# A change to a kernel

A Trainium2 kernel in raw Bass. Each change is traced through the code before it is run; then its result is given, and at the end why.

## The reference

~~~python
import numpy as np
import jax
import jax.numpy as jnp
def _softmax(x, axis=-1):
    return jax.nn.softmax(x, axis=axis)
def _gelu(x):
    return jax.nn.gelu(x, approximate=True)
def _silu(x):
    return jax.nn.silu(x)
def _sigmoid(x):
    return jax.nn.sigmoid(x)
def _layernorm(x, axis=-1, eps=1e-5):
    m = jnp.mean(x, axis=axis, keepdims=True)
    v = jnp.var(x, axis=axis, keepdims=True)
    return (x - m) / jnp.sqrt(v + eps)
def _scatter_add(tgt, idx, src, axis=0):
    return tgt.at[idx].add(src)
def _segment_sum(src, seg, n):
    return jax.ops.segment_sum(src, seg, n)
kernel_name = 'mk_adj_preln_d1_adj_64_278616'
def setup_inputs(seed: int = 0):
    np.random.seed(seed)
    _w = jnp.asarray
    def _rec_inputs():
        import jax
        import jax.numpy as jnp
        _gk = jax.random.key(seed)
        x = -9.806e-05 + 1 * jax.random.normal(jax.random.fold_in(_gk, 1), (4096, 64), jnp.float32)
        _a = jax.random.bernoulli(jax.random.fold_in(_gk, 2), 0.000976562, (4096, 4096))
        _af = _a.astype(jnp.float32)
        adj = _af
        return x, adj
    x, adj = _rec_inputs()
    def _L0_gnn_setup():
        import jax, jax.numpy as jnp
        import numpy as np
        N, D_IN, D_OUT = (8192, 64, 64)
        MAX_NEIGH = 100
        DECAY = 0.5
        key = jax.random.key(seed)
        k1, k2, k3, k4 = jax.random.split(key, 4)
        stdv = 1.0 / np.sqrt(D_OUT)
        inputs = {'input': jax.random.normal(k1, (N, D_IN), dtype=jnp.float32), 'adj': jax.random.randint(k2, (N, N), 0, 2).astype(jnp.float32), 'weight': jax.random.uniform(k3, (D_IN, D_OUT), minval=-stdv, maxval=stdv, dtype=jnp.float32), 'bias': jax.random.uniform(k4, (D_OUT,), minval=-stdv, maxval=stdv, dtype=jnp.float32)}
        return inputs
    _L0_gnn_all = _L0_gnn_setup()
    _L0_gnn_in = {k: v for k, v in _L0_gnn_all.items() if k in ('weight', 'bias', )}
    del _L0_gnn_all
    return {
        "x": x,
        "adj": adj,
        "L0_gnn_weight": _L0_gnn_in["weight"],
        "L0_gnn_bias": _L0_gnn_in["bias"],
    }
def reference(x, adj, L0_gnn_weight, L0_gnn_bias):
    import jax
    import jax.numpy as jnp
    def _L0_gnn_ref(input, adj, weight, bias):
        import jax, jax.numpy as jnp
        import numpy as np
        N, D_IN, D_OUT = (8192, 64, 64)
        MAX_NEIGH = 100
        DECAY = 0.5
        support = input @ weight
        mask = (adj != 0).astype(support.dtype)
        rank = jnp.cumsum(mask, axis=1)
        deg = rank[:, -1:]
        k = jnp.minimum(deg, float(MAX_NEIGH))
        pos = rank - (deg - k)
        w = mask * jnp.where(pos > 0, DECAY ** (k - pos), 0.0)
        out = w @ support + bias
        return out
    h = jnp.maximum(_layernorm(x, axis=-1), 0.0)
    x = x + _L0_gnn_ref(h, adj, L0_gnn_weight, L0_gnn_bias)
    return x
_drawn_inputs = setup_inputs
def setup_inputs(seed=0):
    import zlib
    import numpy as np
    out = dict(_drawn_inputs(seed))
    spreads = {}
    factors = {}
    for name, (base, spread) in spreads.items():
        noise = np.random.default_rng([zlib.crc32(name.encode()), seed]).standard_normal(out[name].shape)
        drawn = base * np.exp(spread * noise) if base else spread * noise
        out[name] = jnp.asarray(drawn.astype(out[name].dtype))
    for name, factor in factors.items():
        out[name] = (out[name] * factor).astype(out[name].dtype)
    return out
~~~

## The kernel

This version passes the check below.

~~~python
from contextlib import ExitStack
import concourse.bass as bass
from concourse import mybir
from concourse.alu_op_type import AluOpType as ALU
P = 128
MAX_NEIGH = 100
EPS = 1e-5
PARTS = 3
def decayed_neighbour_layer(nc, x, adj, weight, bias, out):
    F32, BF16, I16 = mybir.dt.float32, mybir.dt.bfloat16, mybir.dt.int16
    ACT = mybir.ActivationFunctionType
    X = mybir.AxisListType.X
    N, D = x.shape
    BLOCKS = N // P
    TILES = 8
    GROUPS = 2
    GT = TILES // GROUPS
    GR = GT * P
    ROWS = TILES * P
    SUPERS = N // ROWS
    CB = 4
    CC = CB * P
    CHUNKS = BLOCKS // CB
    LB = 8
    LOOPS = BLOCKS // LB
    LEAD = 5
    W3 = PARTS * D
    ONE = 1 << 7
    SHIFT = 127 - MAX_NEIGH
    QB = BLOCKS // 4
    ctx = ExitStack()
    with ctx:
        def sb(name, shape, dt):
            return ctx.enter_context(nc.sbuf_tensor(name, shape, dt))
        def sem(name):
            return ctx.enter_context(nc.semaphore(name))
        adj_sb = sb("adj_sb", [P, 2, TILES, CC], F32)
        nat = sb("nat", [P, 2, TILES, CC], BF16)
        mask_t = sb("mask_t", [P, 2, GROUPS, GR, 2], BF16)
        wts = sb("wts", [P, 2, ROWS], BF16)
        sp = sb("sp", [P, BLOCKS, W3], BF16)
        x_sb = sb("x_sb", [P, BLOCKS, D], F32)
        xb = sb("xb", [P, BLOCKS * D], F32)
        xc = sb("xc", [P, BLOCKS, D], F32)
        h = sb("h", [P, BLOCKS, D], F32)
        h_t = sb("h_t", [D, BLOCKS, P], F32)
        sup = sb("sup", [P, BLOCKS, D], F32)
        red = sb("red", [P, TILES, D], F32)
        out_sb = sb("out_sb", [P, BLOCKS * D], F32)
        stat = sb("stat", [P, 8, BLOCKS], F32)
        bias_sb = sb("bias_sb", [P, D], F32)
        w_sb = sb("w_sb", [D, D], F32)
        ident = sb("ident", [P, P], F32)
        cnt_w = sb("cnt_w", [P, P], BF16)
        car_w = sb("car_w", [P, P], BF16)
        tr_ps = ctx.enter_context(nc.psum_tensor("tr_ps", [P, GROUPS, 512], F32))
        cnt_ps = ctx.enter_context(nc.psum_tensor("cnt_ps", [P, GROUPS, 512], F32))
        acc_ps = ctx.enter_context(nc.psum_tensor("acc_ps", [P, TILES // 2, 512], F32))
        x_landed = sem("x_landed")
        small_landed = sem("small_landed")
        adj_landed = [sem("adj_landed0"), sem("adj_landed1")]
        out_landed = sem("out_landed")
        const_step = sem("const_step")
        const_ready = sem("const_ready")
        pre_dve = sem("pre_dve")
        pre_act = sem("pre_act")
        h_transposed = sem("h_transposed")
        ht_ready = sem("ht_ready")
        sup_product = sem("sup_product")
        hi_ready = sem("hi_ready")
        parts_ready = sem("parts_ready")
        nat_ready = sem("nat_ready")
        tr_done = sem("tr_done")
        mask_ready = sem("mask_ready")
        counted = sem("counted")
        wts_ready = sem("wts_ready")
        carried = sem("carried")
        product_done = sem("product_done")
        acc_read = sem("acc_read")
        out_ready = sem("out_ready")
        block = ctx.enter_context(nc.Block())
        @block.sync
        def _(sp_):
            sp_.dma_start(x_sb[:], x.rearrange("(b p) d -> p b d", p=P)).then_inc(x_landed, 16)
            def load(row0, c):
                rows = adj[bass.ds(row0, ROWS), N - (c + 1) * CC:N - c * CC]
                sp_.dma_start(adj_sb[:, c % 2], rows.rearrange("(t p) c -> p t c", p=P)).then_inc(adj_landed[c % 2], 16)
            with sp_.Fori(0, SUPERS) as s:
                row0 = sp_.snap(s * ROWS)
                for c in range(CHUNKS):
                    sp_.wait_ge(nat_ready, s * (CHUNKS * 4) + c * 4)
                    sp_.nop(nofuse=True)
                    load(row0, c)
            for i in range(2):
                sp_.wait_ge(adj_landed[i], 16 * SUPERS * CHUNKS // 2)
                sp_.sem_inc(adj_landed[i], 16)
        @block.gpsimd
        def _(pool):
            pool.dma_start(w_sb[:], weight).then_inc(small_landed, 16)
            pool.dma_start(bias_sb[:], bias.rearrange("(a d) -> a d", a=1).broadcast_to([P, D])).then_inc(small_landed, 16)
            pool.memset(ident[:], 0.0).then_inc(const_step, 1)
            pool.memset(cnt_w[:], -float(ONE)).then_inc(const_step, 1)
            pool.memset(car_w[:], 0.0).then_inc(const_step, 1)
            pool.wait_ge(const_step, 3)
            pool.affine_select(out=ident[:], in_=ident[:], compare_op=ALU.not_equal, fill=1.0, base=0,
                               pattern=[[-1, P]], channel_multiplier=1).then_inc(const_step, 1)
            pool.affine_select(out=cnt_w[:], in_=cnt_w[:], compare_op=ALU.is_gt, fill=0.0, base=0,
                               pattern=[[-1, P]], channel_multiplier=1).then_inc(const_step, 1)
            pool.affine_select(out=car_w[:], in_=car_w[:], compare_op=ALU.is_gt, fill=-float(ONE), base=0,
                               pattern=[[-1, P]], channel_multiplier=1).then_inc(const_step, 1)
            pool.wait_ge(const_step, 6)
            pool.affine_select(out=cnt_w[:], in_=cnt_w[:], compare_op=ALU.not_equal, fill=float(MAX_NEIGH * ONE), base=0,
                               pattern=[[-1, P]], channel_multiplier=1).then_inc(const_ready, 1)
            pool.affine_select(out=car_w[:], in_=car_w[:], compare_op=ALU.not_equal, fill=-float((MAX_NEIGH + 1) * ONE),
                               base=0, pattern=[[-1, P]], channel_multiplier=1).then_inc(const_ready, 1)
            with pool.Fori(0, SUPERS) as s:
                row0, col0 = pool.snap(s * ROWS), pool.snap(s * (TILES * D))
                pool.wait_ge(out_ready, s + 1)
                pool.nop(nofuse=True)
                pool.dma_start(out[bass.ds(row0, ROWS), :].rearrange("(t p) d -> p t d", p=P),
                               out_sb[:, bass.ds(col0, TILES * D)].rearrange("p (t d) -> p t d", d=D)
                               ).then_inc(out_landed, 16)
            pool.wait_ge(out_landed, 16 * SUPERS)
        @block.scalar
        def _(act):
            act.wait_ge(pre_dve, 3)
            act.activation(h[:], xc[:], ACT.Square).then_inc(pre_act, 1)
            act.wait_ge(pre_dve, 5)
            act.activation(stat[:, 3], stat[:, 2], ACT.Sqrt).then_inc(pre_act, 1)
            for e in range(4):
                for i in range(2):
                    b0 = e * QB + i * 4
                    act.wait_ge(h_transposed, 2 * e + i + 1)
                    act.activation(h_t[:, b0:b0 + 4], acc_ps[0:D, i].rearrange("p (t r) -> p t r", r=P), ACT.Relu
                                   ).then_inc(ht_ready, 1)
                act.wait_ge(sup_product, e + 1)
                act.activation(sp[:, e * QB:(e + 1) * QB, 0:D], acc_ps[:, 2 + e % 2].rearrange("p (b d) -> p b d", d=D),
                               ACT.Copy, scale=float(2 ** SHIFT)).then_inc(hi_ready, 1)
            def encode(n0, t):
                for g in range(GROUPS):
                    act.wait_ge(counted, 2 * n0 + 2 * t + g + 1)
                    if g == 0:
                        act.wait_ge(product_done, n0 + t)
                    act.activation(wts[:, t % 2, g * GR:(g + 1) * GR].bitcast(I16), cnt_ps[:, g], ACT.Relu
                                   ).then_inc(wts_ready, 1)
            with act.Fori(0, SUPERS) as s:
                with act.Fori(0, LOOPS) as q:
                    for t in range(LB):
                        encode(s * BLOCKS + q * LB, t)
        @block.vector
        def _(dve):
            dve.sem_inc(nat_ready, 4)
            def natural(n0, t):
                k, i = t // 4, t % 4
                dve.wait_ge(adj_landed[k % 2], n0 * 2 + 16 * (k // 2 + 1))
                if k >= 1:
                    dve.wait_ge(tr_done, n0 + 4 * k - 4 + i // 2)
                src = adj_sb[:, k % 2, 2 * i:2 * i + 2].rearrange("p t (pr h w) -> p (t pr) h w", h=2, w=P)
                dst = nat[:, k % 2, 2 * i:2 * i + 2].rearrange("p t (pr w h) -> p (t pr) h w", h=2, w=P)
                dve.tensor_scalar(dst, src, 0.0, None, ALU.not_equal).then_inc(nat_ready, 1)
            def evacuate(n0, t):
                p, g = t // 2, t % 2
                dve.wait_ge(tr_done, n0 + t + 2)
                if p >= 1:
                    dve.wait_ge(carried, n0 * 2 + 4 * p - 4 + g)
                dve.tensor_copy(mask_t[:, p % 2, g], tr_ps[:, g].bitcast(BF16).rearrange("p (r h) -> p r h", h=2)
                                ).then_inc(mask_ready, 1)
            dve.wait_ge(x_landed, 16)
            dve.tensor_reduce(stat[:, 0], x_sb[:], X, ALU.add).then_inc(pre_dve, 1)
            dve.wait_ge(pre_dve, 1)
            dve.tensor_scalar(stat[:, 1], stat[:, 0], 1.0 / D, None, ALU.mult).then_inc(pre_dve, 1)
            dve.wait_ge(pre_dve, 2)
            dve.tensor_tensor(xc[:], x_sb[:], bcast(stat[:, 1], D), ALU.subtract).then_inc(pre_dve, 1)
            dve.wait_ge(pre_act, 1)
            dve.tensor_reduce(stat[:, 0], h[:], X, ALU.add).then_inc(pre_dve, 1)
            dve.wait_ge(pre_dve, 4)
            dve.tensor_scalar(stat[:, 2], stat[:, 0], 1.0 / D, EPS, ALU.mult, ALU.add).then_inc(pre_dve, 1)
            dve.wait_ge(pre_act, 2)
            dve.reciprocal(stat[:, 4], stat[:, 3]).then_inc(pre_dve, 1)
            dve.wait_ge(pre_dve, 6)
            dve.tensor_tensor(stat[:, 5], stat[:, 4], stat[:, 4], ALU.mult).then_inc(pre_dve, 1)
            dve.wait_ge(pre_dve, 7)
            dve.tensor_tensor(stat[:, 6], stat[:, 5], stat[:, 2], ALU.mult).then_inc(pre_dve, 1)
            dve.wait_ge(pre_dve, 8)
            dve.tensor_scalar(stat[:, 5], stat[:, 6], -0.5, 1.5, ALU.mult, ALU.add).then_inc(pre_dve, 1)
            dve.wait_ge(pre_dve, 9)
            dve.tensor_tensor(stat[:, 7], stat[:, 5], stat[:, 4], ALU.mult).then_inc(pre_dve, 1)
            dve.wait_ge(pre_dve, 10)
            dve.tensor_tensor(h[:], xc[:], bcast(stat[:, 7], D), ALU.mult).then_inc(pre_dve, 1)
            for t in range(LEAD):
                natural(0, t)
            dve.wait_ge(small_landed, 32)
            dve.tensor_tensor(xb[:].rearrange("p (b d) -> p b d", d=D), x_sb[:], bcast_mid(bias_sb[:], BLOCKS), ALU.add)
            for e in range(4):
                blk = slice(e * QB, (e + 1) * QB)
                dve.wait_ge(hi_ready, e + 1)
                dve.tensor_scalar(sup[:, blk], acc_ps[:, 2 + e % 2].rearrange("p (b d) -> p b d", d=D),
                                  float(2 ** SHIFT), None, ALU.mult).then_inc(parts_ready, 1)
                dve.wait_ge(parts_ready, 4 * e + 1)
                dve.tensor_tensor(sup[:, blk], sup[:, blk], sp[:, blk, 0:D], ALU.subtract).then_inc(parts_ready, 1)
                dve.wait_ge(parts_ready, 4 * e + 2)
                dve.tensor_copy(sp[:, blk, D:2 * D], sup[:, blk]).then_inc(parts_ready, 1)
                dve.wait_ge(parts_ready, 4 * e + 3)
                dve.tensor_tensor(sp[:, blk, 2 * D:W3], sup[:, blk], sp[:, blk, D:2 * D], ALU.subtract
                                  ).then_inc(parts_ready, 1)
            for t in range(2):
                evacuate(0, t)
            with dve.Fori(0, SUPERS) as s:
                with dve.Fori(0, LOOPS) as q:
                    for t in range(LB):
                        natural(s * BLOCKS + q * LB, t + LEAD)
                        evacuate(s * BLOCKS + q * LB, t + 2)
                cols = bass.ds(dve.snap(s * (TILES * D)), TILES * D)
                dve.wait_ge(product_done, s * BLOCKS + BLOCKS + 1)
                dve.wait_ge(out_ready, s)
                for a in range(TILES // 2):
                    dve.tensor_reduce(red[:, 2 * a:2 * a + 2],
                                      acc_ps[:, a, 0:2 * W3].rearrange("p (t k d) -> p t d k", t=2, d=D),
                                      X, ALU.add).then_inc(acc_read, 1)
                dve.wait_ge(acc_read, s * (TILES // 2) + TILES // 2)
                dve.tensor_tensor(out_sb[:, cols], red[:].rearrange("p t d -> p (t d)"), xb[:, cols], ALU.add
                                  ).then_inc(out_ready, 1)
        @block.tensor
        def _(pe):
            pe.sem_inc(tr_done, 1)
            pe.sem_inc(carried, 1)
            pe.sem_inc(product_done, 1)
            pe.wait_ge(pre_dve, 11)
            pe.wait_ge(const_ready, 2)
            pe.wait_ge(small_landed, 32)
            for e in range(4):
                for i in range(2):
                    if e:
                        pe.wait_ge(ht_ready, 2 * e + i - 1)
                    for t in range(4):
                        last = pe.transpose(acc_ps[0:D, i, t * P:(t + 1) * P], h[:, BLOCKS - 1 - (e * QB + i * 4 + t)], ident[:])
                    last.then_inc(h_transposed, 1)
                pe.wait_ge(ht_ready, 2 * e + 2)
                if e >= 2:
                    pe.wait_ge(hi_ready, e - 1)
                    pe.wait_ge(parts_ready, 4 * (e - 2) + 1)
                for t in range(QB):
                    last = pe.matmul(acc_ps[:, 2 + e % 2, t * D:(t + 1) * D], h_t[:, e * QB + t], w_sb[:],
                                     start=True, stop=True)
                last.then_inc(sup_product, 1)
            def transpose(n0, t):
                k, pr, g = t // 4, 1 - t // 2 % 2, t % 2
                pe.wait_ge(nat_ready, n0 + 4 * k + 2 * g + 6)
                if t >= 2:
                    pe.wait_ge(mask_ready, n0 + t - 1)
                for i in range(GT):
                    words = nat[:, k % 2, g * GT + i, pr * 2 * P:(pr + 1) * 2 * P].bitcast(F32)
                    last = pe.transpose(tr_ps[:, g, i * P:(i + 1) * P], words, ident[:])
                last.then_inc(tr_done, 1)
            def masks(t, g):
                return mask_t[:, t // 2 % 2, g, :, 1 - t % 2]
            def count(n0, t, first):
                for g in range(GROUPS):
                    pe.wait_ge(mask_ready, n0 + 2 * (t // 2) + g + 1)
                    pe.matmul(cnt_ps[:, g], cnt_w[:], masks(t, g), start=first, stop=True,
                              skip_group_check=True).then_inc(counted, 1)
            def carry(n0, t):
                for g in range(GROUPS):
                    pe.wait_ge(wts_ready, 2 * n0 + 2 * t + g + 1)
                    pe.matmul(cnt_ps[:, g], car_w[:], masks(t, g), start=False, stop=True,
                              skip_group_check=True).then_inc(carried, 1)
            def product(o, t, first):
                for i in range(TILES):
                    rhs = sp[:, o].rearrange("p a n -> p (a n)") if not isinstance(o, int) else sp[:, o]
                    last = pe.matmul(acc_ps[:, i // 2, (i % 2) * W3:(i % 2 + 1) * W3],
                                     wts[:, t % 2, i * P:(i + 1) * P], rhs,
                                     start=first and i % 2 == 0, stop=True, skip_group_check=True)
                last.then_inc(product_done, 1)
                return last
            for t in range(2):
                transpose(0, t)
            pe.wait_ge(parts_ready, 16)
            with pe.Fori(0, SUPERS) as s:
                for t in range(LB):
                    n0 = s * BLOCKS
                    count(n0, t, t == 0)
                    transpose(n0, t + 2)
                    if t == 1:
                        pe.wait_ge(acc_read, s * (TILES // 2))
                    if t:
                        product(t - 1, t - 1, t == 1)
                    carry(n0, t)
                with pe.Fori(1, LOOPS) as q:
                    n0 = s * BLOCKS + q * LB
                    for t in range(LB):
                        count(n0, t, False)
                        transpose(n0, t + 2)
                        product(bass.ds(q * LB + (t - 1), 1), t - 1, False)
                        carry(n0, t)
                product(BLOCKS - 1, BLOCKS - 1, False)
def bcast(ap, n):
    return ap.unsqueeze(2).broadcast_to([ap.shape[0], ap.shape[1], n])
def bcast_mid(ap, n):
    return ap.unsqueeze(1).broadcast_to([ap.shape[0], n, ap.shape[1]])
_INS = ["x", "adj", "L0_gnn_weight", "L0_gnn_bias"]
def kernel(**inputs):
    import numpy as np
    import concourse.bacc as bacc
    from concourse.bass_utils import run_bass_kernel_spmd as run
    nc = bacc.Bacc("TRN2", target_bir_lowering=False, num_devices=1)
    arrays, args = {}, []
    for name in _INS:
        a = np.ascontiguousarray(inputs[name])
        arrays[f"in_{name}"] = a
        args.append(nc.dram_tensor(f"in_{name}", a.shape, mybir.dt.from_np(a.dtype), kind="ExternalInput").ap())
    args.append(nc.dram_tensor("out_x", inputs["x"].shape, mybir.dt.float32, kind="ExternalOutput").ap())
    decayed_neighbour_layer(nc, *args)
    return run(nc, [arrays], core_ids=[0]).results[0]["out_x"]
~~~

## The check

Each version is built for the chip and then run in the instruction-level simulator with its race detector on. The run must end, and the outputs must be finite and agree with the reference within bounds. A version can fail by a data race, a semaphore race, a deadlock, NaN or inf, wrong values, a read of memory that it has not written, or a refusal by the build. The simulator fills memory that was never written with NaN and refuses most reads of bytes that still belong to an earlier tile. The race detector takes semaphore waits and drains, with what follows from them, as order. Queue order serves between TensorE's matmuls and transposes, except in the row-tile case below; on another engine it does not order a compute instruction's write after an earlier compute instruction's read, whatever the distance. It also counts as data races, when nothing orders them, two engines on one PSUM bank and 32-partition quadrant, reads included; two matmuls from different row tiles of one tiling mode into one bank and quadrant; and two Pool instructions in which different Q7 cores both read or both write the same 16 partitions, the cores being counted from each operand's start partition. A wait on an engine's compute instruction covers its earlier compute instructions. Most reads of SBUF or PSUM bytes last written under another tensor's name are refused, padding included.

## Change 1, to the kernel above

~~~diff
--- before.py
+++ after.py
@@ -11,111 +11,143 @@
     ACT = mybir.ActivationFunctionType
     X = mybir.AxisListType.X
     N, D = x.shape
-    BLOCKS = N // P
     TILES = 8
     GROUPS = 2
     GT = TILES // GROUPS
     GR = GT * P
     ROWS = TILES * P
     SUPERS = N // ROWS
+    BC = P - 1
+    BLOCKS = N // BC
+    TAIL = N - BLOCKS * BC
     CB = 4
-    CC = CB * P
     CHUNKS = BLOCKS // CB
-    LB = 8
+    CW = TAIL + CB * BC
+    LB = 2 * CB
     LOOPS = BLOCKS // LB
-    LEAD = 5
+    ALL = BLOCKS + 1
+    STEPS = GROUPS * ALL
     W3 = PARTS * D
     ONE = 1 << 7
+    FULL = MAX_NEIGH * ONE
     SHIFT = 127 - MAX_NEIGH
-    QB = BLOCKS // 4
+    XT = N // P
+    SETS = [(b, min(8, ALL - b)) for b in range(0, ALL, 8)]
+    assert TAIL == 32 and BLOCKS % LB == 0
     ctx = ExitStack()
     with ctx:
         def sb(name, shape, dt):
             return ctx.enter_context(nc.sbuf_tensor(name, shape, dt))
         def sem(name):
             return ctx.enter_context(nc.semaphore(name))
-        adj_sb = sb("adj_sb", [P, 2, TILES, CC], F32)
-        nat = sb("nat", [P, 2, TILES, CC], BF16)
-        mask_t = sb("mask_t", [P, 2, GROUPS, GR, 2], BF16)
+        adj_sb = sb("adj_sb", [P, 2, TILES, CW], F32)
+        mask_t = sb("mask_t", [P, 2, ROWS], BF16)
+        mask_tail = sb("mask_tail", [P, ROWS], BF16)
         wts = sb("wts", [P, 2, ROWS], BF16)
-        sp = sb("sp", [P, BLOCKS, W3], BF16)
-        x_sb = sb("x_sb", [P, BLOCKS, D], F32)
-        xb = sb("xb", [P, BLOCKS * D], F32)
-        xc = sb("xc", [P, BLOCKS, D], F32)
-        h = sb("h", [P, BLOCKS, D], F32)
-        h_t = sb("h_t", [D, BLOCKS, P], F32)
-        sup = sb("sup", [P, BLOCKS, D], F32)
+        wts_tail = sb("wts_tail", [P, ROWS], BF16)
+        sp = sb("sp", [P, ALL, W3], BF16)
+        xs = sb("xs", [P, ALL, D], F32)
+        xb = sb("xb", [P, XT * D], F32)
+        xc = sb("xc", [P, ALL, D], F32)
+        h = sb("h", [P, ALL, D], F32)
+        h_t = sb("h_t", [D, ALL, P], F32)
+        sup = sb("sup", [P, ALL, D], F32)
         red = sb("red", [P, TILES, D], F32)
-        out_sb = sb("out_sb", [P, BLOCKS * D], F32)
-        stat = sb("stat", [P, 8, BLOCKS], F32)
+        out_sb = sb("out_sb", [P, XT * D], F32)
+        stat = sb("stat", [P, 8, ALL], F32)
         bias_sb = sb("bias_sb", [P, D], F32)
         w_sb = sb("w_sb", [D, D], F32)
         ident = sb("ident", [P, P], F32)
+        ident_h = sb("ident_h", [P, P], BF16)
         cnt_w = sb("cnt_w", [P, P], BF16)
-        car_w = sb("car_w", [P, P], BF16)
-        tr_ps = ctx.enter_context(nc.psum_tensor("tr_ps", [P, GROUPS, 512], F32))
+        cnt_tail = sb("cnt_tail", [P, P], BF16)
+        tr_ps = [ctx.enter_context(nc.psum_tensor(f"tr_ps{g}", [P, 1024], BF16)) for g in range(GROUPS)]
         cnt_ps = ctx.enter_context(nc.psum_tensor("cnt_ps", [P, GROUPS, 512], F32))
         acc_ps = ctx.enter_context(nc.psum_tensor("acc_ps", [P, TILES // 2, 512], F32))
+        x_zeroed = sem("x_zeroed")
         x_landed = sem("x_landed")
+        x_tail_landed = sem("x_tail_landed")
         small_landed = sem("small_landed")
         adj_landed = [sem("adj_landed0"), sem("adj_landed1")]
         out_landed = sem("out_landed")
         const_step = sem("const_step")
         const_ready = sem("const_ready")
-        pre_dve = sem("pre_dve")
-        pre_act = sem("pre_act")
+        norm_step = sem("norm_step")
+        norm_act = sem("norm_act")
         h_transposed = sem("h_transposed")
         ht_ready = sem("ht_ready")
         sup_product = sem("sup_product")
         hi_ready = sem("hi_ready")
-        parts_ready = sem("parts_ready")
-        nat_ready = sem("nat_ready")
+        parts_step = sem("parts_step")
         tr_done = sem("tr_done")
         mask_ready = sem("mask_ready")
+        carry_ready = sem("carry_ready")
         counted = sem("counted")
         wts_ready = sem("wts_ready")
-        carried = sem("carried")
         product_done = sem("product_done")
         acc_read = sem("acc_read")
         out_ready = sem("out_ready")
         block = ctx.enter_context(nc.Block())
         @block.sync
         def _(sp_):
-            sp_.dma_start(x_sb[:], x.rearrange("(b p) d -> p b d", p=P)).then_inc(x_landed, 16)
-            def load(row0, c):
-                rows = adj[bass.ds(row0, ROWS), N - (c + 1) * CC:N - c * CC]
-                sp_.dma_start(adj_sb[:, c % 2], rows.rearrange("(t p) c -> p t c", p=P)).then_inc(adj_landed[c % 2], 16)
+            by_block = x[TAIL:N, :].rearrange("(b p) d -> p b d", p=BC)
+            for p0, p1 in ((0, 112), (112, BC)):
+                sp_.dma_start(xs[1 + p0:1 + p1, 0:BLOCKS], by_block[p0:p1]).then_inc(x_landed, 16)
+            sp_.wait_ge(x_zeroed, 2)
+            sp_.dma_start(xs[0:TAIL, BLOCKS], x[0:TAIL, :]).then_inc(x_tail_landed, 16)
             with sp_.Fori(0, SUPERS) as s:
                 row0 = sp_.snap(s * ROWS)
                 for c in range(CHUNKS):
-                    sp_.wait_ge(nat_ready, s * (CHUNKS * 4) + c * 4)
+                    if c == 1:
+                        free = STEPS
+                    else:
+                        free = (STEPS if c else 0) + GROUPS * CB * ((c - 2) % CHUNKS + 1)
+                    sp_.wait_ge(tr_done, s * STEPS + free)
                     sp_.nop(nofuse=True)
-                    load(row0, c)
-            for i in range(2):
-                sp_.wait_ge(adj_landed[i], 16 * SUPERS * CHUNKS // 2)
-                sp_.sem_inc(adj_landed[i], 16)
+                    hi = N - c * CB * BC
+                    lo = 0 if c == CHUNKS - 1 else hi - CB * BC - 1
+                    rows = adj[bass.ds(row0, ROWS), lo:hi]
+                    sp_.dma_start(adj_sb[:, c % 2, :, CW - (hi - lo):CW], rows.rearrange("(t p) c -> p t c", p=P)
+                                  ).then_inc(adj_landed[c % 2], 16)
+            sp_.wait_ge(adj_landed[0], 16 * SUPERS * CHUNKS // 2)
+            sp_.sem_inc(adj_landed[0], 16)
         @block.gpsimd
         def _(pool):
+            pool.memset(xs[:, BLOCKS], 0.0).then_inc(x_zeroed, 1)
+            pool.memset(xs[0:1, 0:BLOCKS], 0.0).then_inc(x_zeroed, 1)
             pool.dma_start(w_sb[:], weight).then_inc(small_landed, 16)
             pool.dma_start(bias_sb[:], bias.rearrange("(a d) -> a d", a=1).broadcast_to([P, D])).then_inc(small_landed, 16)
-            pool.memset(ident[:], 0.0).then_inc(const_step, 1)
-            pool.memset(cnt_w[:], -float(ONE)).then_inc(const_step, 1)
-            pool.memset(car_w[:], 0.0).then_inc(const_step, 1)
-            pool.wait_ge(const_step, 3)
-            pool.affine_select(out=ident[:], in_=ident[:], compare_op=ALU.not_equal, fill=1.0, base=0,
-                               pattern=[[-1, P]], channel_multiplier=1).then_inc(const_step, 1)
-            pool.affine_select(out=cnt_w[:], in_=cnt_w[:], compare_op=ALU.is_gt, fill=0.0, base=0,
-                               pattern=[[-1, P]], channel_multiplier=1).then_inc(const_step, 1)
-            pool.affine_select(out=car_w[:], in_=car_w[:], compare_op=ALU.is_gt, fill=-float(ONE), base=0,
-                               pattern=[[-1, P]], channel_multiplier=1).then_inc(const_step, 1)
-            pool.wait_ge(const_step, 6)
-            pool.affine_select(out=cnt_w[:], in_=cnt_w[:], compare_op=ALU.not_equal, fill=float(MAX_NEIGH * ONE), base=0,
-                               pattern=[[-1, P]], channel_multiplier=1).then_inc(const_ready, 1)
-            pool.affine_select(out=car_w[:], in_=car_w[:], compare_op=ALU.not_equal, fill=-float((MAX_NEIGH + 1) * ONE),
-                               base=0, pattern=[[-1, P]], channel_multiplier=1).then_inc(const_ready, 1)
+            pool.dma_start(xb[:].rearrange("p (t d) -> p t d", d=D), x.rearrange("(t p) d -> p t d", p=P)
+                           ).then_inc(small_landed, 16)
+            steps = [0]
+            def const(instruction):
+                instruction.then_inc(const_step, 1)
+                steps[0] += 1
+                pool.wait_ge(const_step, steps[0])
+            def diagonal(tile, op, fill, base=0):
+                n = tile.shape[1]
+                const(pool.affine_select(out=tile, in_=tile, compare_op=op, fill=fill, base=base,
+                                         pattern=[[-1, n]], channel_multiplier=1))
+            const(pool.memset(ident[:], 0.0))
+            diagonal(ident[:], ALU.not_equal, 1.0)
+            const(pool.memset(ident_h[:], 0.0))
+            diagonal(ident_h[:], ALU.not_equal, 1.0)
+            const(pool.memset(cnt_w[:], -float(ONE)))
+            diagonal(cnt_w[:], ALU.is_gt, 0.0)
+            diagonal(cnt_w[:], ALU.not_equal, float(FULL))
+            const(pool.memset(cnt_w[0:1, :], -1.0))
+            const(pool.memset(cnt_w[:, 0:1], float(ONE)))
+            const(pool.memset(cnt_w[0:1, 0:1], 1.0))
+            const(pool.memset(cnt_tail[:], -float(ONE)))
+            diagonal(cnt_tail[:], ALU.is_gt, 0.0)
+            diagonal(cnt_tail[:], ALU.not_equal, float(FULL))
+            const(pool.memset(cnt_tail[TAIL:TAIL + 1, :], -1.0))
+            const(pool.memset(cnt_tail[:, TAIL:P], 0.0))
+            const(pool.memset(mask_tail[:], 0.0))
+            pool.sem_inc(const_ready, 1)
             with pool.Fori(0, SUPERS) as s:
                 row0, col0 = pool.snap(s * ROWS), pool.snap(s * (TILES * D))
-                pool.wait_ge(out_ready, s + 1)
+                pool.wait_ge(out_ready, s + 2)
                 pool.nop(nofuse=True)
                 pool.dma_start(out[bass.ds(row0, ROWS), :].rearrange("(t p) d -> p t d", p=P),
                                out_sb[:, bass.ds(col0, TILES * D)].rearrange("p (t d) -> p t d", d=D)
@@ -123,180 +155,227 @@
             pool.wait_ge(out_landed, 16 * SUPERS)
         @block.scalar
         def _(act):
-            act.wait_ge(pre_dve, 3)
-            act.activation(h[:], xc[:], ACT.Square).then_inc(pre_act, 1)
-            act.wait_ge(pre_dve, 5)
-            act.activation(stat[:, 3], stat[:, 2], ACT.Sqrt).then_inc(pre_act, 1)
-            for e in range(4):
-                for i in range(2):
-                    b0 = e * QB + i * 4
-                    act.wait_ge(h_transposed, 2 * e + i + 1)
-                    act.activation(h_t[:, b0:b0 + 4], acc_ps[0:D, i].rearrange("p (t r) -> p t r", r=P), ACT.Relu
-                                   ).then_inc(ht_ready, 1)
+            act.wait_ge(norm_step, 3)
+            act.activation(h[:], xc[:], ACT.Square).then_inc(norm_act, 1)
+            act.wait_ge(norm_step, 5)
+            act.activation(stat[:, 3], stat[:, 2], ACT.Sqrt).then_inc(norm_act, 1)
+            done = 0
+            for e, (b0, nb) in enumerate(SETS):
+                for b in range(b0, b0 + nb, 4):
+                    n = min(4, b0 + nb - b)
+                    done += 1
+                    act.wait_ge(h_transposed, done)
+                    act.activation(h_t[:, b:b + n], acc_ps[0:D, (b - b0) // 4, 0:n * P].rearrange("p (t r) -> p t r", r=P),
+                                   ACT.Relu).then_inc(ht_ready, 1)
                 act.wait_ge(sup_product, e + 1)
-                act.activation(sp[:, e * QB:(e + 1) * QB, 0:D], acc_ps[:, 2 + e % 2].rearrange("p (b d) -> p b d", d=D),
+                act.activation(sp[:, b0:b0 + nb, 0:D], acc_ps[:, 2 + e % 2, 0:nb * D].rearrange("p (b d) -> p b d", d=D),
                                ACT.Copy, scale=float(2 ** SHIFT)).then_inc(hi_ready, 1)
-            def encode(n0, t):
-                for g in range(GROUPS):
-                    act.wait_ge(counted, 2 * n0 + 2 * t + g + 1)
-                    if g == 0:
-                        act.wait_ge(product_done, n0 + t)
-                    act.activation(wts[:, t % 2, g * GR:(g + 1) * GR].bitcast(I16), cnt_ps[:, g], ACT.Relu
-                                   ).then_inc(wts_ready, 1)
             with act.Fori(0, SUPERS) as s:
+                def encode(n, t, dst):
+                    for g in range(GROUPS):
+                        act.wait_ge(counted, s * STEPS + n * GROUPS + g + 1)
+                        cols = slice(g * GR, (g + 1) * GR)
+                        act.activation(dst[:, cols].bitcast(I16), cnt_ps[0:dst.shape[0], g], ACT.Relu
+                                       ).then_inc(wts_ready, 1)
                 with act.Fori(0, LOOPS) as q:
                     for t in range(LB):
-                        encode(s * BLOCKS + q * LB, t)
+                        encode(q * LB + t, t, wts[:, t % 2])
+                encode(BLOCKS, 0, wts_tail[:])
         @block.vector
         def _(dve):
-            dve.sem_inc(nat_ready, 4)
-            def natural(n0, t):
-                k, i = t // 4, t % 4
-                dve.wait_ge(adj_landed[k % 2], n0 * 2 + 16 * (k // 2 + 1))
-                if k >= 1:
-                    dve.wait_ge(tr_done, n0 + 4 * k - 4 + i // 2)
-                src = adj_sb[:, k % 2, 2 * i:2 * i + 2].rearrange("p t (pr h w) -> p (t pr) h w", h=2, w=P)
-                dst = nat[:, k % 2, 2 * i:2 * i + 2].rearrange("p t (pr w h) -> p (t pr) h w", h=2, w=P)
-                dve.tensor_scalar(dst, src, 0.0, None, ALU.not_equal).then_inc(nat_ready, 1)
-            def evacuate(n0, t):
-                p, g = t // 2, t % 2
-                dve.wait_ge(tr_done, n0 + t + 2)
-                if p >= 1:
-                    dve.wait_ge(carried, n0 * 2 + 4 * p - 4 + g)
-                dve.tensor_copy(mask_t[:, p % 2, g], tr_ps[:, g].bitcast(BF16).rearrange("p (r h) -> p r h", h=2)
-                                ).then_inc(mask_ready, 1)
-            dve.wait_ge(x_landed, 16)
-            dve.tensor_reduce(stat[:, 0], x_sb[:], X, ALU.add).then_inc(pre_dve, 1)
-            dve.wait_ge(pre_dve, 1)
-            dve.tensor_scalar(stat[:, 1], stat[:, 0], 1.0 / D, None, ALU.mult).then_inc(pre_dve, 1)
-            dve.wait_ge(pre_dve, 2)
-            dve.tensor_tensor(xc[:], x_sb[:], bcast(stat[:, 1], D), ALU.subtract).then_inc(pre_dve, 1)
-            dve.wait_ge(pre_act, 1)
-            dve.tensor_reduce(stat[:, 0], h[:], X, ALU.add).then_inc(pre_dve, 1)
-            dve.wait_ge(pre_dve, 4)
-            dve.tensor_scalar(stat[:, 2], stat[:, 0], 1.0 / D, EPS, ALU.mult, ALU.add).then_inc(pre_dve, 1)
-            dve.wait_ge(pre_act, 2)
-            dve.reciprocal(stat[:, 4], stat[:, 3]).then_inc(pre_dve, 1)
-            dve.wait_ge(pre_dve, 6)
-            dve.tensor_tensor(stat[:, 5], stat[:, 4], stat[:, 4], ALU.mult).then_inc(pre_dve, 1)
-            dve.wait_ge(pre_dve, 7)
-            dve.tensor_tensor(stat[:, 6], stat[:, 5], stat[:, 2], ALU.mult).then_inc(pre_dve, 1)
-            dve.wait_ge(pre_dve, 8)
-            dve.tensor_scalar(stat[:, 5], stat[:, 6], -0.5, 1.5, ALU.mult, ALU.add).then_inc(pre_dve, 1)
-            dve.wait_ge(pre_dve, 9)
-            dve.tensor_tensor(stat[:, 7], stat[:, 5], stat[:, 4], ALU.mult).then_inc(pre_dve, 1)
-            dve.wait_ge(pre_dve, 10)
-            dve.tensor_tensor(h[:], xc[:], bcast(stat[:, 7], D), ALU.mult).then_inc(pre_dve, 1)
-            for t in range(LEAD):
-                natural(0, t)
-            dve.wait_ge(small_landed, 32)
-            dve.tensor_tensor(xb[:].rearrange("p (b d) -> p b d", d=D), x_sb[:], bcast_mid(bias_sb[:], BLOCKS), ALU.add)
-            for e in range(4):
-                blk = slice(e * QB, (e + 1) * QB)
+            dve.sem_inc(mask_ready, GROUPS)
+            dve.sem_inc(acc_read, TILES // 2)
+            dve.sem_inc(out_ready, 1)
+            def group(tile, g):
+                return tile[:, g * GR:(g + 1) * GR]
+            def masks(base, n, t, g):
+                dve.wait_ge(tr_done, base + (STEPS + n * GROUPS + g + 1))
+                dst, rows = (mask_tail, TAIL) if t is None else (mask_t[:, t % 2], P)
+                dve.tensor_scalar(dst[0:rows, g * GR:(g + 1) * GR], tr_ps[g][0:rows, 0:GR], 0.0, None, ALU.not_equal
+                                  ).then_inc(mask_ready, 1)
+            def carry(base, n, t, g, tail=False):
+                dve.wait_ge(wts_ready, base + (n * GROUPS + g + 1))
+                dst = mask_tail[TAIL:TAIL + 1] if tail else mask_t[0:1, (t + 1) % 2]
+                dve.tensor_scalar(dst[:, g * GR:(g + 1) * GR], wts[0:1, t % 2, g * GR:(g + 1) * GR].bitcast(I16),
+                                  float(FULL), None, ALU.min).then_inc(carry_ready, 1)
+            def no_carry(g):
+                dve.memset(mask_t[0:1, 0, g * GR:(g + 1) * GR], 0.0).then_inc(carry_ready, 1)
+            dve.wait_ge(x_landed, 32)
+            dve.wait_ge(x_tail_landed, 16)
+            dve.tensor_reduce(stat[:, 0], xs[:], X, ALU.add).then_inc(norm_step, 1)
+            dve.wait_ge(norm_step, 1)
+            dve.tensor_scalar(stat[:, 1], stat[:, 0], 1.0 / D, None, ALU.mult).then_inc(norm_step, 1)
+            dve.wait_ge(norm_step, 2)
+            dve.tensor_tensor(xc[:], xs[:], per_row(stat[:, 1], D), ALU.subtract).then_inc(norm_step, 1)
+            dve.wait_ge(norm_act, 1)
+            dve.tensor_reduce(stat[:, 0], h[:], X, ALU.add).then_inc(norm_step, 1)
+            dve.wait_ge(norm_step, 4)
+            dve.tensor_scalar(stat[:, 2], stat[:, 0], 1.0 / D, EPS, ALU.mult, ALU.add).then_inc(norm_step, 1)
+            dve.wait_ge(norm_act, 2)
+            dve.reciprocal(stat[:, 4], stat[:, 3]).then_inc(norm_step, 1)
+            dve.wait_ge(norm_step, 6)
+            dve.tensor_tensor(stat[:, 5], stat[:, 4], stat[:, 4], ALU.mult).then_inc(norm_step, 1)
+            dve.wait_ge(norm_step, 7)
+            dve.tensor_tensor(stat[:, 6], stat[:, 5], stat[:, 2], ALU.mult).then_inc(norm_step, 1)
+            dve.wait_ge(norm_step, 8)
+            dve.tensor_scalar(stat[:, 5], stat[:, 6], -0.5, 1.5, ALU.mult, ALU.add).then_inc(norm_step, 1)
+            dve.wait_ge(norm_step, 9)
+            dve.tensor_tensor(stat[:, 7], stat[:, 5], stat[:, 4], ALU.mult).then_inc(norm_step, 1)
+            dve.wait_ge(norm_step, 10)
+            dve.tensor_tensor(h[:], xc[:], per_row(stat[:, 7], D), ALU.mult).then_inc(norm_step, 1)
+            for e, (b0, nb) in enumerate(SETS):
+                blk = slice(b0, b0 + nb)
                 dve.wait_ge(hi_ready, e + 1)
-                dve.tensor_scalar(sup[:, blk], acc_ps[:, 2 + e % 2].rearrange("p (b d) -> p b d", d=D),
-                                  float(2 ** SHIFT), None, ALU.mult).then_inc(parts_ready, 1)
-                dve.wait_ge(parts_ready, 4 * e + 1)
-                dve.tensor_tensor(sup[:, blk], sup[:, blk], sp[:, blk, 0:D], ALU.subtract).then_inc(parts_ready, 1)
-                dve.wait_ge(parts_ready, 4 * e + 2)
-                dve.tensor_copy(sp[:, blk, D:2 * D], sup[:, blk]).then_inc(parts_ready, 1)
-                dve.wait_ge(parts_ready, 4 * e + 3)
+                dve.tensor_scalar(sup[:, blk], acc_ps[:, 2 + e % 2, 0:nb * D].rearrange("p (b d) -> p b d", d=D),
+                                  float(2 ** SHIFT), None, ALU.mult).then_inc(parts_step, 1)
+                dve.wait_ge(parts_step, 4 * e + 1)
+                dve.tensor_tensor(sup[:, blk], sup[:, blk], sp[:, blk, 0:D], ALU.subtract).then_inc(parts_step, 1)
+                dve.wait_ge(parts_step, 4 * e + 2)
+                dve.tensor_copy(sp[:, blk, D:2 * D], sup[:, blk]).then_inc(parts_step, 1)
+                dve.wait_ge(parts_step, 4 * e + 3)
                 dve.tensor_tensor(sp[:, blk, 2 * D:W3], sup[:, blk], sp[:, blk, D:2 * D], ALU.subtract
-                                  ).then_inc(parts_ready, 1)
+                                  ).then_inc(parts_step, 1)
+            dve.wait_ge(const_ready, 1)
             for t in range(2):
-                evacuate(0, t)
+                for g in range(GROUPS):
+                    masks(0, t, t, g)
+            for g in range(GROUPS):
+                dve.wait_ge(mask_ready, GROUPS + g + 1)
+                no_carry(g)
+            dve.wait_ge(small_landed, 48)
+            x3 = xb[:].rearrange("p (t d) -> p t d", d=D)
+            dve.tensor_tensor(x3, x3, bias_sb[:].unsqueeze(1).broadcast_to([P, XT, D]), ALU.add).then_inc(norm_step, 1)
             with dve.Fori(0, SUPERS) as s:
-                with dve.Fori(0, LOOPS) as q:
+                base = s * STEPS
+                with dve.Fori(0, LOOPS - 1) as q:
+                    inner = base + q * (LB * GROUPS)
                     for t in range(LB):
-                        natural(s * BLOCKS + q * LB, t + LEAD)
-                        evacuate(s * BLOCKS + q * LB, t + 2)
+                        for g in range(GROUPS):
+                            carry(inner, t, t, g)
+                            masks(inner, t + 2, t, g)
+                for t in range(LB):
+                    n = BLOCKS - LB + t
+                    for g in range(GROUPS):
+                        carry(base, n, t, g, tail=t == LB - 1)
+                        if t < LB - 2:
+                            masks(base, n + 2, t, g)
+                        elif t == LB - 2:
+                            masks(base, BLOCKS, None, g)
+                        else:
+                            masks(base, ALL, 0, g)
+                for g in range(GROUPS):
+                    dve.wait_ge(mask_ready, base + (STEPS + GROUPS + GROUPS + g + 1))
+                    no_carry(g)
+                for g in range(GROUPS):
+                    masks(base, ALL + 1, 1, g)
                 cols = bass.ds(dve.snap(s * (TILES * D)), TILES * D)
-                dve.wait_ge(product_done, s * BLOCKS + BLOCKS + 1)
-                dve.wait_ge(out_ready, s)
+                dve.wait_ge(product_done, s + 1)
+                dve.wait_ge(out_ready, s + 1)
                 for a in range(TILES // 2):
                     dve.tensor_reduce(red[:, 2 * a:2 * a + 2],
                                       acc_ps[:, a, 0:2 * W3].rearrange("p (t k d) -> p t d k", t=2, d=D),
                                       X, ALU.add).then_inc(acc_read, 1)
-                dve.wait_ge(acc_read, s * (TILES // 2) + TILES // 2)
+                dve.wait_ge(acc_read, s * (TILES // 2) + TILES)
                 dve.tensor_tensor(out_sb[:, cols], red[:].rearrange("p t d -> p (t d)"), xb[:, cols], ALU.add
                                   ).then_inc(out_ready, 1)
         @block.tensor
         def _(pe):
-            pe.sem_inc(tr_done, 1)
-            pe.sem_inc(carried, 1)
-            pe.sem_inc(product_done, 1)
-            pe.wait_ge(pre_dve, 11)
-            pe.wait_ge(const_ready, 2)
-            pe.wait_ge(small_landed, 32)
-            for e in range(4):
-                for i in range(2):
-                    if e:
-                        pe.wait_ge(ht_ready, 2 * e + i - 1)
-                    for t in range(4):
-                        last = pe.transpose(acc_ps[0:D, i, t * P:(t + 1) * P], h[:, BLOCKS - 1 - (e * QB + i * 4 + t)], ident[:])
+            pe.sem_inc(tr_done, STEPS)
+            pe.wait_ge(norm_step, 11)
+            pe.wait_ge(const_ready, 1)
+            pe.wait_ge(small_landed, 48)
+            evacuated = 0
+            for e, (b0, nb) in enumerate(SETS):
+                if e:
+                    pe.wait_ge(ht_ready, evacuated)
+                for b in range(b0, b0 + nb, 4):
+                    n = min(4, b0 + nb - b)
+                    for t in range(n):
+                        src = h[:, BLOCKS - 1 - (b + t) if b + t < BLOCKS else BLOCKS]
+                        last = pe.transpose(acc_ps[0:D, (b - b0) // 4, t * P:(t + 1) * P], src, ident[:])
                     last.then_inc(h_transposed, 1)
-                pe.wait_ge(ht_ready, 2 * e + 2)
+                    evacuated += 1
+                pe.wait_ge(ht_ready, evacuated)
                 if e >= 2:
                     pe.wait_ge(hi_ready, e - 1)
-                    pe.wait_ge(parts_ready, 4 * (e - 2) + 1)
-                for t in range(QB):
-                    last = pe.matmul(acc_ps[:, 2 + e % 2, t * D:(t + 1) * D], h_t[:, e * QB + t], w_sb[:],
+                    pe.wait_ge(parts_step, 4 * (e - 2) + 1)
+                for t in range(nb):
+                    last = pe.matmul(acc_ps[:, 2 + e % 2, t * D:(t + 1) * D], h_t[:, b0 + t], w_sb[:],
                                      start=True, stop=True)
                 last.then_inc(sup_product, 1)
-            def transpose(n0, t):
-                k, pr, g = t // 4, 1 - t // 2 % 2, t % 2
-                pe.wait_ge(nat_ready, n0 + 4 * k + 2 * g + 6)
-                if t >= 2:
-                    pe.wait_ge(mask_ready, n0 + t - 1)
+            def transpose(base, landed, n, t, g):
+                if t is not None and t % CB == 0 and g == 0:
+                    pe.wait_ge(adj_landed[t // CB], landed)
+                pe.wait_ge(mask_ready, base + (n * GROUPS + g + 1))
+                if t is None:
+                    buf, col = 1, 0
+                else:
+                    buf, col = t // CB, TAIL - 1 + (CB - 1 - t % CB) * BC
                 for i in range(GT):
-                    words = nat[:, k % 2, g * GT + i, pr * 2 * P:(pr + 1) * 2 * P].bitcast(F32)
-                    last = pe.transpose(tr_ps[:, g, i * P:(i + 1) * P], words, ident[:])
+                    words = adj_sb[:, buf, g * GT + i, col:col + P].bitcast(BF16).rearrange("p (c h) -> p c h", h=2)
+                    last = pe.transpose(tr_ps[g][:, i * P:(i + 1) * P], words[:, :, 1], ident_h[:])
                 last.then_inc(tr_done, 1)
-            def masks(t, g):
-                return mask_t[:, t // 2 % 2, g, :, 1 - t % 2]
-            def count(n0, t, first):
-                for g in range(GROUPS):
-                    pe.wait_ge(mask_ready, n0 + 2 * (t // 2) + g + 1)
-                    pe.matmul(cnt_ps[:, g], cnt_w[:], masks(t, g), start=first, stop=True,
-                              skip_group_check=True).then_inc(counted, 1)
-            def carry(n0, t):
-                for g in range(GROUPS):
-                    pe.wait_ge(wts_ready, 2 * n0 + 2 * t + g + 1)
-                    pe.matmul(cnt_ps[:, g], car_w[:], masks(t, g), start=False, stop=True,
-                              skip_group_check=True).then_inc(carried, 1)
-            def product(o, t, first):
-                for i in range(TILES):
-                    rhs = sp[:, o].rearrange("p a n -> p (a n)") if not isinstance(o, int) else sp[:, o]
-                    last = pe.matmul(acc_ps[:, i // 2, (i % 2) * W3:(i % 2 + 1) * W3],
-                                     wts[:, t % 2, i * P:(i + 1) * P], rhs,
+            def count(base, n, t, g):
+                pe.wait_ge(carry_ready, base + (n * GROUPS + g + 1))
+                if t is None:
+                    mm = pe.matmul(cnt_ps[:, g], cnt_tail[:], mask_tail[:, g * GR:(g + 1) * GR],
+                                   start=True, stop=True)
+                else:
+                    mm = pe.matmul(cnt_ps[:, g], cnt_w[:], mask_t[:, t % 2, g * GR:(g + 1) * GR],
+                                   start=True, stop=True)
+                mm.then_inc(counted, 1)
+            def product(o, t, g, first=False):
+                for i in range(g * GT, (g + 1) * GT):
+                    if t is None:
+                        lhs, rhs = wts_tail[:, i * P:(i + 1) * P], sp[:, o]
+                    else:
+                        lhs, rhs = wts[:, t % 2, i * P:(i + 1) * P], sp[:, o]
+                    last = pe.matmul(acc_ps[:, i // 2, (i % 2) * W3:(i % 2 + 1) * W3], lhs, rhs,
                                      start=first and i % 2 == 0, stop=True, skip_group_check=True)
-                last.then_inc(product_done, 1)
                 return last
             for t in range(2):
-                transpose(0, t)
-            pe.wait_ge(parts_ready, 16)
+                for g in range(GROUPS):
+                    transpose(0, 16, t, t, g)
+            pe.wait_ge(parts_step, 4 * len(SETS))
             with pe.Fori(0, SUPERS) as s:
+                base = s * STEPS
+                lands = s * (16 * CHUNKS // 2)
                 for t in range(LB):
-                    n0 = s * BLOCKS
-                    count(n0, t, t == 0)
-                    transpose(n0, t + 2)
                     if t == 1:
-                        pe.wait_ge(acc_read, s * (TILES // 2))
-                    if t:
-                        product(t - 1, t - 1, t == 1)
-                    carry(n0, t)
-                with pe.Fori(1, LOOPS) as q:
-                    n0 = s * BLOCKS + q * LB
+                        pe.wait_ge(acc_read, s * (TILES // 2) + TILES // 2)
+                    for g in range(GROUPS):
+                        count(base, t, t, g)
+                        if t:
+                            product(t - 1, t - 1, g, first=t == 1)
+                        transpose(base, lands + (16 if t + 2 < LB else 32), t + 2, (t + 2) % LB, g)
+                with pe.Fori(1, LOOPS - 1) as q:
+                    inner = base + q * (LB * GROUPS)
                     for t in range(LB):
-                        count(n0, t, False)
-                        transpose(n0, t + 2)
-                        product(bass.ds(q * LB + (t - 1), 1), t - 1, False)
-                        carry(n0, t)
-                product(BLOCKS - 1, BLOCKS - 1, False)
-def bcast(ap, n):
+                        for g in range(GROUPS):
+                            count(inner, t, t, g)
+                            product(q * LB + (t - 1), t - 1, g)
+                            transpose(inner, lands + q * 16 + (16 if t + 2 < LB else 32), t + 2, (t + 2) % LB, g)
+                for t in range(LB):
+                    n = BLOCKS - LB + t
+                    for g in range(GROUPS):
+                        count(base, n, t, g)
+                        product(n - 1, t - 1, g)
+                        if t < LB - 2:
+                            transpose(base, lands + 16 * LOOPS, n + 2, t + 2, g)
+                        elif t == LB - 2:
+                            transpose(base, None, BLOCKS, None, g)
+                        else:
+                            transpose(base, lands + 16 * (LOOPS + 1), ALL, 0, g)
+                for g in range(GROUPS):
+                    count(base, BLOCKS, None, g)
+                    product(BLOCKS - 1, LB - 1, g)
+                    transpose(base, None, ALL + 1, 1, g)
+                for g in range(GROUPS):
+                    pe.wait_ge(wts_ready, base + (STEPS - GROUPS + g + 1))
+                    last = product(BLOCKS, None, g)
+                last.then_inc(product_done, 1)
+def per_row(ap, n):
     return ap.unsqueeze(2).broadcast_to([ap.shape[0], ap.shape[1], n])
-def bcast_mid(ap, n):
-    return ap.unsqueeze(1).broadcast_to([ap.shape[0], n, ap.shape[1]])
 _INS = ["x", "adj", "L0_gnn_weight", "L0_gnn_bias"]
 def kernel(**inputs):
     import numpy as np
~~~

### Trace

1. The diff, hunk by hunk.
   - Constants: blocks become 127 columns plus a 32-column tail. N=4096 gives BLOCKS=32, TAIL=32, CW=540, ALL=33, STEPS=66, CHUNKS=8, LB=8, LOOPS=4.
   - Buffers: `nat` and `car_w` go. `mask_tail`, `wts_tail`, `ident_h`, `cnt_tail` and `xs` come. `tr_ps` becomes two BF16 tensors.
   - Semaphores: `nat_ready` and `carried` go. `carry_ready`, `x_zeroed` and `x_tail_landed` come.
   - sync: split x loads, and adjacency loads gated by `tr_done`.
   - gpsimd: zeroing, the xb load, serial constants, `out_ready` shifted by 1.
   - scalar: `SETS` loop; `encode` without its `product_done` wait.
   - vector: `masks`, `carry`, `no_carry`.
   - tensor: BF16 transposes, a count that takes the carry in row 0, tail products.

2. Space. `tr_ps` takes two banks of 1024 x 2 bytes, `cnt_ps` two and `acc_ps` four: eight in all. SBUF loses `nat` and gains a few KiB, far under the limit.

3. Are all bytes of `adj_sb` written before they are read? Chunk 0 has hi=4096, lo=3587, width 509, landing in columns 31:540. Block t reads from `TAIL - 1 + (CB - 1 - t % CB) * BC`, so 412 for t=0 and 31 for t=3. Chunk 7 has lo=0 and width 540, and the tail transpose reads buffer 1, columns 0:128. All are written.

4. Is `xs` complete? Partitions 1..127 of blocks 0..31 come from the two DMAs. Partition 0 and block 32 come from the memsets, and the tail DMA waits for `x_zeroed` 2. DVE waits for 32 and 16, so it is ordered after all five. Zero rows give variance EPS, then h=0 and sp=0, with no NaN.

5. Do the constants encode the right weights? `cnt_w` is 12800 on the diagonal, -128 below it (p>j), -1 in row 0 and 128 in column 0, with 1 at the corner. A set mask gives 12800 - 128*after - carry. Output row 0 is 128*count + carry, at most 227*128=29056, which is finite as BF16 bits and meets a zero row of sp. The tail uses row 32 likewise. Each Pool constant is followed by a wait, so the write starting at partition 32, done by another Q7 core, is ordered with its neighbours.

6. Are the transposes legal? `words[:, :, 1]` is the high half of each fp32, 0 or 0x3F80.

7. The SETS phase. Nine evacuations are counted alike on ACT and PE. For e=4, PE waits for `hi_ready` 3 and `parts_step` 9, which are set 2's readers of bank 2. This agrees.

8. Does `encode` lose its guard on `wts`? `counted` for n is raised by count(n), which follows product(n-2, g) on PE, and PE completes in order. The `carry_ready` wait inside count(n) covers the DVE read of row 0. Closed.

9. The first write of `carry` into row 0 of `mask_t` comes after `masks` for that block on the same engine, with only `wts_ready` waited on. That is write after write on the DVE queue. The check's stated exception concerns a write after a read, so this stays a lesser doubt.

10. `tr_done` and `mask_ready`, first trips. `mask_ready` starts at 2 through `dve.sem_inc(mask_ready, GROUPS)`. The mask of index m=2n+g takes it to m+3. transpose(n,g) waits for 2n+g+1, the mask of n-1. The prologue's `dve.wait_ge(mask_ready, GROUPS + g + 1)` asks for 3+g, the mask of block 0, already issued. `tr_done` starts at 66, and masks(0,0) waits for 67, which the first transpose gives.

11. SP load gates. c=0 waits for 0+8*((-2)%8+1)=56 and c=1 for 66, both met by the initial 66 in super 0. c=2 waits for 66+8=74, the eight transposes of blocks 0..3. No cycle arises here.

12. `carry_ready`. Two `no_carry` plus 64 carries plus two more `no_carry` per super keep count(n) at base+2n+g+1. This agrees for a middle block and for count(32), at 65 and 66.

13. The end of super 0 on DVE, base=0. Prologue: four masks take `mask_ready` to 6. The inner loop, q=0..2, issues 3*8*2=48 masks, giving 54. The last eight trips issue 16 more: blocks 26..31, then the tail (t=6), then ALL=33 (t=7). That gives 70.

14. Next on DVE comes `dve.wait_ge(mask_ready, base + (STEPS + GROUPS + GROUPS + g + 1))`. For g=0 this is 66+2+2+0+1=71. The value is 70. Could another increment supply the missing one? `mask_ready` is raised only by the initial `sem_inc` and by `masks`, all in the vector block. The next raises are the two `masks(base, ALL + 1, 1, g)`, which stand after this wait in the same stream. They would take it to 71 and 72.

15. Does the prologue confirm which mask is meant? There 3+g named block 0 of the coming super. One super later the same mask is 66+3+g=69+g, reached at t=7. The wait asks for 71+g, the mask of block 1 of the next super, which has not been issued. So the vector queue waits for its own later instruction.

16. Consequence for the others. PE can finish the tail product, since it needs `wts_ready` 65 and 66 and `carry_ready` up to 66, and can issue transpose(34). It then waits for `carry_ready` 67, which `no_carry` never gives. Pool waits for `out_ready` 2, raised only after the DVE wait. Nothing frees the wait, whatever the schedule.

17. Weighing. Layout, weights, bank use and the other counts agree. The stop in step 14 is certain in super 0 and precedes any output. The ordering doubt of step 9 is only possible. The forecast is a hang.

Verdict before the run: it deadlocks (chance of passing: 3 in 100).

### Result

The version failed with a data race.

~~~text
RaceCondition: Single-core race (core 0)
WRITE(mask_t) without proper synchronization with prior op WRITE(mask_t) which is DVE instruction #40, but this WRITE is only synchronized with DVE instructions through #39.
Prior Instruction I-492 : DVE TensorScalarPtr wait:S[tr_done]>=R[DVE_tmp_489] out=[dt.bfloat16@mask_t_set:[[2048, 128], [1, 512]]] in=[dt.bfloat16@tr_ps0_set:[[1024, 128], [1, 512]], 0] op0=AluOpType.not_equal reverse0=False op1=AluOpType.bypass reverse1=False apply_transpose=False is_tensor_scalar_addr=False is_scalar_tensor_tensor=False is_tensor_tensor_scan=False negate_second_output=False  update:S[mask_ready]++1
Current Instruction I-504 : DVE TensorScalarPtr wait:S[wts_ready]>=R[DVE_tmp_501] out=[dt.bfloat16@mask_t_set:[[2048, 1], [1, 512]]] in=[dt.int16@wts_set+1024:[[2048, 1], [1, 512]], 12800] op0=AluOpType.min reverse0=False op1=AluOpType.bypass reverse1=False apply_transpose=False is_tensor_scalar_addr=False is_scalar_tensor_tensor=False is_tensor_tensor_scan=False negate_second_output=False  update:S[carry_ready]++1
~~~

## Trying a fix

Step 9 found the race: I-504, `carry` for block 1, is covered through #39, not the block 2 mask I-492. `carry` must wait for `mask_ready` at base+2n+g+5. Step 14's wait of 71+g needs its already issued mask, 69+g; otherwise the cured race uncovers that hang.

~~~diff
--- before.py
+++ after.py
@@ -195,4 +195,5 @@
                                   ).then_inc(mask_ready, 1)
             def carry(base, n, t, g, tail=False):
+                dve.wait_ge(mask_ready, base + ((n + 2) * GROUPS + g + 1))
                 dve.wait_ge(wts_ready, base + (n * GROUPS + g + 1))
                 dst = mask_tail[TAIL:TAIL + 1] if tail else mask_t[0:1, (t + 1) % 2]
@@ -265,5 +266,5 @@
                             masks(base, ALL, 0, g)
                 for g in range(GROUPS):
-                    dve.wait_ge(mask_ready, base + (STEPS + GROUPS + GROUPS + g + 1))
+                    dve.wait_ge(mask_ready, base + (STEPS + GROUPS + g + 1))
                     no_carry(g)
                 for g in range(GROUPS):
~~~

Each `carry` now follows completion of the full mask write of block n+1, whose increment stands earlier in the vector stream; at n=31 it names the tail mask, 67+g, also issued. The super-end waits become 69+g, reached by the masks of ALL. No semaphore total changes and no cycle appears. Later supers have not yet run, so a hidden wrong count or value remains possible, but the recounted totals agree. Chance of passing: 87 in 100.

The patched version passed the check.

The run confirms that both edits together end without a race or hang and with agreeing values. It tested neither alone, so it does not prove that the old wait of 71+g would have hung; the count does. The patched version was not run on a chip. The patch cures the race by a real completion wait. It adds a wait where the first carry was already covered, and at n=31, where the tail mask writes rows 0 to 31 and the carry row 32, and gives up no part of the change.

## Why change 1 failed

The deciding rule is the check's: queue order serves between TensorE's matmuls and transposes, except in the row-tile case, so two VectorE writes to the same bytes need a wait or an explicit drain. Before the change the carry was a TensorE matmul into `cnt_ps`, and `mask_t` had no second write to patch.

Harm on a chip is unclear: the Trainium skill's VectorE page measures a same-engine read after write as unsafe, but two VectorE operations stand between these writes.

For the second fault, a queue cannot wait for an increment that stands later in its own stream.

The trace in hindsight. Step 9 went wrong. It saw a write after a write "with only `wts_ready` waited on" and called it a lesser doubt, reading the check's sentence on writes after reads as if it excused writes after writes.

The very first carry is in fact covered, through `no_carry` and `carry_ready` 1. The t=1 carry is not, and following `wts_ready` 3 back to its VectorE source would have shown it. `no_carry` even has the `mask_ready` wait that `carry` lacks.

Steps 13 to 15 recount correctly, and the second fault is real by the code, but the race comes first and that hang was not run. The patched version asks for 69+g there.

Step 5 named another Q7 core for the write starting at partition 32. Cores count from the operand's start, and the waits order it anyway.

To carry over. When a change makes one VectorE instruction patch part of what an earlier VectorE instruction wrote, follow the patch's wait back to the last VectorE instruction it covers, and check that this is not before the first write. Do this on the first loop trips before ranking a later hang first.
